# Lead section of phase 1: order of high and low products across neighbouring chunks, loading of chunk 0 and of x, warm-up count

A Trainium2 kernel in raw Bass, reviewed for correctness before it was run.

## The reference

~~~python
import numpy as np
import jax
import jax.numpy as jnp
def _softmax(x, axis=-1):
    return jax.nn.softmax(x, axis=axis)
def _gelu(x):
    return jax.nn.gelu(x, approximate=True)
def _silu(x):
    return jax.nn.silu(x)
def _sigmoid(x):
    return jax.nn.sigmoid(x)
def _layernorm(x, axis=-1, eps=1e-05):
    m = jnp.mean(x, axis=axis, keepdims=True)
    v = jnp.var(x, axis=axis, keepdims=True)
    return (x - m) / jnp.sqrt(v + eps)
def _scatter_add(tgt, idx, src, axis=0):
    return tgt.at[idx].add(src)
def _segment_sum(src, seg, n):
    return jax.ops.segment_sum(src, seg, n)
kernel_name = 'mk_adj_resnorm_d2_adj_r2_e39ee8'
def setup_inputs(seed: int=0):
    np.random.seed(seed)
    _w = jnp.asarray
    def _rec_inputs():
        import jax
        import jax.numpy as jnp
        _gk = jax.random.key(seed)
        x = -0.000929 + 1 * jax.random.normal(jax.random.fold_in(_gk, 1), (4096, 128), jnp.float32)
        _a = jax.random.bernoulli(jax.random.fold_in(_gk, 2), 0.00195312, (4096, 4096))
        _a = jnp.logical_or(_a, jnp.swapaxes(_a, -1, -2))
        _a = jnp.logical_or(_a, jnp.eye(4096, dtype=bool))
        _af = _a.astype(jnp.float32)
        _af = _af * jax.random.uniform(jax.random.fold_in(_gk, 3), (4096, 4096), jnp.float32, 0.05, 5.41998)
        adj = _af
        return (x, adj)
    x, adj = _rec_inputs()
    def _L0_gnn_setup():
        import jax, jax.numpy as jnp
        import numpy as np
        IN_F, OUT_F = (128, 128)
        R, LEV, N = (2, 2, 4096)
        JD = (R - 1) * LEV + 1
        key = jax.random.key(seed)
        ks = jax.random.split(key, 7)
        x = jax.random.normal(ks[0], (N, IN_F), dtype=jnp.float32)
        d_list = jax.random.uniform(ks[1], (JD, N), dtype=jnp.float32)
        U = jax.random.normal(ks[2], (N, N), dtype=jnp.float32)
        Vt = jax.random.normal(ks[3], (N, N), dtype=jnp.float32)
        bound = float(np.sqrt(6.0 / (IN_F + OUT_F)))
        weight = jax.random.uniform(ks[4], (IN_F, OUT_F), dtype=jnp.float32, minval=-bound, maxval=bound)
        filt = jax.random.uniform(ks[5], (JD, N), dtype=jnp.float32, minval=0.9, maxval=1.1)
        bias = jnp.zeros((OUT_F,), dtype=jnp.float32)
        return {'x': x, 'd_list': d_list, 'U': U, 'Vt': Vt, 'weight': weight, 'filt': filt, 'bias': bias}
    _L0_gnn_all = _L0_gnn_setup()
    _L0_gnn_in = {k: v for k, v in _L0_gnn_all.items() if k in ('d_list', 'weight', 'filt', 'bias')}
    del _L0_gnn_all
    def _L1_gnn_setup():
        import jax, jax.numpy as jnp
        import numpy as np
        N = 8192
        IN_DIM = 128
        OUT_DIM = 128
        def _message(X, A, W):
            deg = jnp.sum(A, axis=1, keepdims=True)
            A_norm = A / jnp.where(deg > 0, deg, 1.0)
            return A_norm @ X @ W
        key = jax.random.key(seed)
        k1, k2, k3, k4 = jax.random.split(key, 4)
        X = jax.random.normal(k1, (N, IN_DIM), dtype=jnp.float32)
        A = jax.random.uniform(k2, (N, N), dtype=jnp.float32)
        W_in = jax.random.normal(k3, (IN_DIM, OUT_DIM), dtype=jnp.float32) / np.sqrt(IN_DIM)
        W_out = jax.random.normal(k4, (IN_DIM, OUT_DIM), dtype=jnp.float32) / np.sqrt(IN_DIM)
        return {'X': X, 'A': A, 'W_in': W_in, 'W_out': W_out}
    _L1_gnn_all = _L1_gnn_setup()
    _L1_gnn_in = {k: v for k, v in _L1_gnn_all.items() if k in ('W_in', 'W_out')}
    del _L1_gnn_all
    return {'x': x, 'adj': adj, 'L0_gnn_d_list': _L0_gnn_in['d_list'], 'L0_gnn_weight': _L0_gnn_in['weight'], 'L0_gnn_filt': _L0_gnn_in['filt'], 'L0_gnn_bias': _L0_gnn_in['bias'], 'L1_gnn_W_in': _L1_gnn_in['W_in'], 'L1_gnn_W_out': _L1_gnn_in['W_out']}
def reference(x, adj, L0_gnn_d_list, L0_gnn_weight, L0_gnn_filt, L0_gnn_bias, L1_gnn_W_in, L1_gnn_W_out):
    import jax
    import jax.numpy as jnp
    def _L0_gnn_ref(x, d_list, U, Vt, weight, filt, bias):
        import jax, jax.numpy as jnp
        import numpy as np
        IN_F, OUT_F = (128, 128)
        R, LEV, N = (2, 2, 4096)
        JD = (R - 1) * LEV + 1
        xw = x @ weight
        Vxw = Vt @ xw
        scale = jnp.sum(d_list * filt * d_list, axis=0)
        out = U @ (scale[:, None] * Vxw)
        return out + bias
    def _L1_gnn_ref(X, A, W_in, W_out):
        import jax, jax.numpy as jnp
        import numpy as np
        N = 8192
        IN_DIM = 128
        OUT_DIM = 128
        def _message(X, A, W):
            deg = jnp.sum(A, axis=1, keepdims=True)
            A_norm = A / jnp.where(deg > 0, deg, 1.0)
            return A_norm @ X @ W
        X_in = _message(X, A, W_in)
        X_out = _message(X, A.T, W_out)
        return X_in + X_out
    x = _layernorm(x + _L0_gnn_ref(x, L0_gnn_d_list, adj, adj, L0_gnn_weight, L0_gnn_filt, L0_gnn_bias), axis=-1)
    x = _layernorm(x + _L1_gnn_ref(x, adj, L1_gnn_W_in, L1_gnn_W_out), axis=-1)
    return x
_drawn_inputs = setup_inputs
def setup_inputs(seed=0):
    import zlib
    import numpy as np
    out = dict(_drawn_inputs(seed))
    spreads = {'L0_gnn_bias': (0.0, 0.1)}
    factors = {}
    for name, (base, spread) in spreads.items():
        noise = np.random.default_rng([zlib.crc32(name.encode()), seed]).standard_normal(out[name].shape)
        drawn = base * np.exp(spread * noise) if base else spread * noise
        out[name] = jnp.asarray(drawn.astype(out[name].dtype))
    for name, factor in factors.items():
        out[name] = (out[name] * factor).astype(out[name].dtype)
    return out
~~~

## The kernel before

This version passed the check below.

~~~python
from contextlib import ExitStack
import concourse.bass as bass
from concourse import mybir
F32 = mybir.dt.float32
F32R = mybir.dt.float32r
BF16 = mybir.dt.bfloat16
ALU = mybir.AluOpType
ACT = mybir.ActivationFunctionType
AX_X = mybir.AxisListType.X
P = 128
TPB = 4
BLK = P * TPB
RING = 6
EPS = 1e-5
LINE = 4 * BLK
WARM = 16
LEAD = 4
def graph_kernel(nc, x_t, adj_b, adjT_b, coef_t, W0, bias, W_in, W_out, ident_d, out):
    NB = adj_b.shape[0]
    NT = NB * TPB
    KD = coef_t.shape[2]
    HB = NB // 2
    lead = [(J, I) for J in range(NB - 2) for I in range(LEAD)]
    lead += [(J, I) for I in range(LEAD) for J in (NB - 2, NB - 1)]
    phase1 = lead + [((I + 1 + k) % NB, I) for I in range(LEAD, NB) for k in range(NB)]
    phase2 = []
    for I in range(NB - 2, -1, -1):
        both, alone = list(range(NB - 1, I, -1)), list(range(I + 1)) if I < LEAD else []
        while both or alone:
            if alone:
                phase2.append((alone.pop(0), I))
            if len(both) > 1 or not alone:
                phase2.append((both.pop(0), I))
    z2_rows = [[("z2", I, J) for J in range(HB, NB)] for I in range(NB)]
    y_rows = [[("y", J, I) for J in range(I + 1)] for I in range(NB)]
    rest = [("z2", I, J) for I in range(NB - 1, -1, -1) for J in range(HB)] + sum(z2_rows[:HB], [])
    for I in range(HB):
        rest += y_rows[I] + z2_rows[HB + I]
    rest += sum(y_rows[HB:], [])
    N1 = len(phase1)
    N2 = N1 + len(phase2)
    N4 = N2 + len(rest)
    chunks = phase1 + phase2 + [c[1:] for c in rest]
    is_z2 = [False] * N2 + [c[0] == "z2" for c in rest]
    last1 = [max(n for n in range(N1) if chunks[n][1] == I) for I in range(NB)]
    x_from = [min(n for n in range(N1) if chunks[n][0] == J) for J in range(NB)]
    HELD = [N1 - 4, N1 - 3, N1 - 2]
    first2 = {I: min(N1 + k for k, c in enumerate(phase2) if c[1] == I) for I in range(NB - 1)}
    last2 = {I: N1 + k for k, (J, I) in enumerate(phase2) if J == I + 1}
    last4 = [n for n in range(N2, N4) if not is_z2[n] and chunks[n][0] == chunks[n][1]]
    last_z2 = [max(n for n in range(N2, N4) if is_z2[n] and chunks[n][1] == J) for J in range(NB)]
    last_sum = [max(n for n in range(N2, N4) if is_z2[n] and chunks[n][0] // HB == k) for k in range(2)]
    w_out_at = {last_z2[J] + (3 + J - HB if J >= HB else 2): J for J in range(NB)}
    w_in_at = {last4[I] + 3: I for I in range(NB - 1)}
    assert not set(w_out_at) & set(w_in_at)
    NAT_H, NAT_Y = {}, {}
    for k, n in enumerate(sorted(list(w_out_at) + list(w_in_at))):
        if n in w_out_at:
            NAT_H[w_out_at[n]] = 2 * NB - LEAD + k
        else:
            NAT_Y[w_in_at[n]] = 2 * NB - LEAD + k
    NAT_Y[NB - 1] = 4 * NB - LEAD - 1
    both = [n for n in range(N1, N2) if chunks[n][0] > chunks[n][1]]
    y_behind, y_rest = {}, list(both)
    for n in range(N1 + 3, N2):
        y_behind[n] = [m for m in y_rest if m <= n - (2 if n >= N1 + 6 else 3)]
        y_rest = y_rest[len(y_behind[n]):]
    y_at = {m: n for n in y_behind for m in y_behind[n]}
    save_at = {I: y_at.get(last2[I], N2 + 1) + (2 if I > NB - 4 else 3) for I in range(NB - 1)}
    turn1 = {28: 0}
    for I in range(1, NB - 1):
        turn1[LEAD * NB + I if I < LEAD else last1[I] + 2] = I
    v_from = {n + 2: turn1[n] for n in turn1}
    v_from[N1 + 1] = NB - 1
    diag1 = {last1[I] + 4: I for I in range(LEAD, NB - 1)}
    def held(n):
        return chunks[n][1] >= LEAD and (chunks[n][0] == chunks[n][1] or n in HELD)
    rank = {}
    def ranked(n):
        rank[n] = len(rank) + 1
    for n in range(N1):
        if not held(n):
            ranked(n)
        if n in diag1:
            ranked(last1[diag1[n]])
    for n in HELD + [N1 - 1]:
        ranked(n)
    for n in range(N1, N2):
        if n not in both:
            ranked(n)
        for m in y_behind.get(n, []):
            ranked(m)
    for n in y_rest + list(range(N2, N4)):
        ranked(n)
    parts = [TPB if n == 0 else 2 if n < LEAD * NB else 1 for n in range(N4)]
    order = sorted(rank, key=rank.get)
    slot_of, landed, landings = [], [], [0] * RING
    for n in range(N4):
        slot = n if n < RING else slot_of[order[n - RING]]
        landings[slot] += 16 if n else 0
        slot_of.append(slot)
        landed.append(landings[slot])
    def with_sums(n):
        J, I = chunks[n]
        return J <= I and I >= LEAD if n < N1 else n < N2 or is_z2[n]
    hi_at, lo_at = [], []
    hi_count = lo_count = 0
    for n in range(N4):
        hi_at.append([hi_count + (t if n < LEAD * NB or with_sums(n) else 0) + 1 for t in range(TPB)])
        lo_at.append([lo_count + t * parts[n] // TPB + 1 for t in range(TPB)])
        hi_count, lo_count = hi_at[n][-1], lo_at[n][-1]
    NAT_O = NB
    def o_saved(I):
        return 2 * NB - 1 - LEAD - I
    with ExitStack() as ctx:
        def sb(name, shape, dt=F32):
            return ctx.enter_context(nc.sbuf_tensor(name, shape, dt))
        def pb(name, banks):
            return ctx.enter_context(nc.psum_tensor(name, [P, banks, BLK], F32))
        def sem(name):
            return ctx.enter_context(nc.semaphore(name))
        CHUNK = 4 * TPB * BLK
        ring_at = nc.sbuf_top // LINE * LINE - 2 * RING * CHUNK
        raw, lo, hi = [], [], []
        for r in range(RING):
            at = ring_at + 2 * r * CHUNK
            raw.append(nc.alloc_sbuf_tensor_at(f"raw{r}", [P, TPB, BLK], F32, offset=at))
            lo.append(nc.alloc_sbuf_tensor_at(f"lo{r}", [P, TPB, BLK], F32R, offset=at))
            hi.append(nc.alloc_sbuf_tensor_at(f"hi{r}", [P, TPB, BLK], F32R, offset=at + CHUNK))
        pair_at = -(-nc.sbuf_base // LINE) * LINE
        sb("unused", [P, (pair_at - nc.sbuf_base) // 32 * 8])
        x_hi = sb("x_hi", [P, NT, P], F32R)
        x_lo = sb("x_lo", [P, NT, P], F32R)
        v_hi = sb("v_hi", [P, NT, P], F32R)
        v_lo = sb("v_lo", [P, NT, P], F32R)
        rows = sb("rows", [P, NT, P])
        part = sb("part", [P, NB - 1, BLK])
        turned = sb("turned", [P, 2, BLK])
        last_z2_turned = sb("last_z2_turned", [P, BLK])
        w0 = sb("w0", [P, P])
        w_in = sb("w_in", [P, P])
        w_out = sb("w_out", [P, P])
        ident = sb("ident", [P, P])
        bias_b = sb("bias_b", [P, P])
        coef = sb("coef", [P, 2, KD, NT])
        ctmp = sb("ctmp", [P, KD, NT])
        scale = sb("scale", [P, NT])
        sums = sb("sums", [P, 2, NT, NB])
        deg = sb("deg", [P, 2, NT])
        dtmp = sb("dtmp", [P, 3, NT])
        eps = sb("eps", [P, 1])
        stats = sb("stats", [P, TPB, 6])
        mv = sb("mv", [P, 2, TPB, 2])
        std = sb("std", [P, 2, TPB])
        rstd = sb("rstd", [P, 2, TPB])
        newt = sb("newt", [P, TPB])
        shift = sb("shift", [P, 2, TPB])
        warm = sb("warm", [P, BLK], BF16)
        assert nc.sbuf_base <= ring_at
        accA = pb("accA", 2)
        accB = pb("accB", 2)
        nat = pb("nat", 2)
        accC = pb("accC", 2)
        z_acc = [accA[:, 0], accA[:, 1], accC[:, 0], accC[:, 1]][:LEAD]
        z_acc += [accA[:, I % 2] for I in range(LEAD, NB)]
        z2_acc = [accC[:, 0], accC[:, 1], accB[:, 1], accB[:, 0]]
        s_x = [sem(f"x_loaded{b}") for b in range(NB)]
        s_early = sem("w0_and_coef_loaded")
        s_small = sem("small_loaded")
        s_piece = [sem(f"first_chunk_half_loaded{h}") for h in range(2)]
        s_raw = [sem(f"raw_loaded{r}") for r in range(RING)]
        s_st = sem("out_stored")
        s_warm = sem("warm_ready")
        s_xhi = sem("x_hi_ready")
        s_hi = sem("hi_ready")
        s_pool = sem("pool_step")
        s_xlo = sem("x_lo_ready")
        s_sc = sem("scale_ready")
        s_tz = sem("turned_by_act")
        s_vhi = sem("v_hi_ready")
        s_ys = sem("y_part_saved")
        s_std = sem("deviation_ready")
        s_lh = sem("last_half_turned")
        s_out = sem("out_ready")
        s_x0 = sem("parts_of_x_block_0_ready")
        s_lo = sem("lo_ready")
        s_v = sem("v_ready")
        s_os = sem("o_taken")
        s_ty = sem("turned_y_ready")
        s_nat = sem("nat_read")
        s_x1 = sem("x1_ready")
        s_var = sem("variance_ready")
        s_rs = sem("scale_shift_ready")
        s_fin = sem("last_tiles_ready")
        s_hl = sem("last_z2_added")
        s_dve = sem("dve_step")
        s_rel = sem("chunks_released")
        s_z1 = sem("z_done")
        s_o = sem("o_done")
        s_n = sem("nat_filled")
        last_bank = [accB[:, 0], accB[:, 1], accC[:, 0], accC[:, 1]]
        early = [(w0[:], W0), (coef[:], coef_t)]
        small = [(ident[:], ident_d),
                 (bias_b[:], bias.rearrange("(a f) -> a f", a=1).broadcast_to([P, P])),
                 (w_out[:], W_out), (w_in[:], W_in)]
        block = ctx.enter_context(nc.Block())
        def block_of(I):
            return slice(TPB * I, TPB * I + TPB)
        def store(queue, I, tiles):
            lo_t, hi_t = TPB * I + tiles[0], TPB * I + tiles[-1] + 1
            queue.dma_start(out[P * lo_t:P * hi_t, :].rearrange("(t p) f -> p t f", p=P),
                            rows[:, lo_t:hi_t, :]).then_inc(s_st, 16)
        def load_half(queue, h):
            J, I = chunks[0]
            at = slice(2 * h, 2 * h + 2)
            queue.dma_start(raw[0][:, at], adjT_b[J, I, :, at]).then_inc(s_piece[h], 16)
        @block.sync
        def _(sp):
            def load(n):
                if n >= RING:
                    sp.wait_ge(s_rel, n - RING + 1)
                a, b = chunks[n]
                src = adj_b if is_z2[n] else adjT_b
                sp.dma_start(raw[slot_of[n]][:], src[a, b]).then_inc(s_raw[slot_of[n]], 16)
            def load_x(b):
                sp.dma_start(rows[:, block_of(b)], x_t[:, block_of(b)]).then_inc(s_x[b], 16)
            load_x(0)
            for n in range(N4):
                for b in range(1, NB):
                    if n == x_from[b] - 1:
                        load_x(b)
                if n == 0:
                    load_half(sp, 0)
                else:
                    load(n)
                if 22 <= n < 22 + len(early):
                    dst, src = early[n - 22]
                    sp.dma_start(dst, src).then_inc(s_early, 16)
                if LEAD * NB + 4 <= n < LEAD * NB + 4 + len(small):
                    dst, src = small[n - LEAD * NB - 4]
                    sp.dma_start(dst, src).then_inc(s_small, 16)
                if n - 16 in last4:
                    r = last4.index(n - 16)
                    sp.wait_ge(s_out, r + 1)
                    store(sp, r, range(TPB))
            for r in range(NB - 1):
                if last4[r] + 16 >= N4:
                    sp.wait_ge(s_out, r + 1)
                    store(sp, r, range(TPB))
            sp.wait_ge(s_fin, 1)
            store(sp, NB - 1, range(0, 2))
            sp.wait_ge(s_st, 16 * (NB + 1))
        @block.scalar
        def _(act):
            def split(n):
                slot = slot_of[n]
                K, C = chunks[n]
                if n:
                    act.wait_ge(s_raw[slot], landed[n])
                if with_sums(n):
                    to = sums[:, 1 if is_z2[n] else 0]
                    for t in range(TPB):
                        nc.scalar.activation(hi[slot][:, t], raw[slot][:, t], ACT.Copy,
                                             accum_out=to[:, TPB * K + t, C:C + 1]).then_inc(s_hi, 1)
                elif n < LEAD * NB:
                    for t in range(TPB):
                        if n == 0:
                            act.wait_ge(s_piece[t // 2], 16)
                        nc.scalar.activation(hi[slot][:, t], raw[slot][:, t], ACT.Copy).then_inc(s_hi, 1)
                else:
                    nc.scalar.activation(hi[slot][:], raw[slot][:], ACT.Copy).then_inc(s_hi, 1)
            def turn_z(I):
                if I < LEAD:
                    act.wait_ge(s_rel, rank[last1[I]])
                else:
                    act.wait_ge(s_z1, I - LEAD + 1)
                if I >= 2:
                    act.wait_ge(s_n, I - 1)
                nc.scalar.activation(turned[:, I % 2], z_acc[I], ACT.Copy).then_inc(s_tz, 1)
            def v_first(I):
                if I == 0:
                    act.wait_ge(s_sc, 1)
                act.wait_ge(s_n, I + 1)
                for t in range(TPB):
                    row = TPB * I + t
                    last = nc.scalar.activation(v_hi[:, row], nat[:, I % 2, P * t:P * t + P], ACT.Identity,
                                                scale=scale[:, row:row + 1])
                last.then_inc(s_vhi, 1)
            def turn_h(J):
                act.wait_ge(s_rel, rank[last_z2[J]])
                if NAT_H[J] < 2 * NB - LEAD + 2:
                    act.wait_ge(s_x1, NB)
                act.wait_ge(s_n, NAT_H[J] - 1)
                nc.scalar.activation(last_z2_turned[:] if J == NB - 1 else turned[:, NAT_H[J] % 2], z2_acc[J % HB],
                                     ACT.Copy).then_inc(s_tz, 1)
            def save_y(I):
                act.wait_ge(s_rel, rank[last2[I]])
                act.wait_ge(s_os, o_saved(I))
                nc.scalar.activation(part[:, I], accA[:, I % 2], ACT.Copy).then_inc(s_ys, 1)
            def deviation(k):
                act.wait_ge(s_var, k + 1)
                nc.scalar.activation(std[:, k % 2], mv[:, k % 2, :, 1], ACT.Sqrt,
                                     bias=eps[:, 0:1]).then_inc(s_std, 1)
            def put_out(k, r, tiles):
                act.wait_ge(s_rs, k - NB + 1)
                for t in tiles:
                    row = TPB * r + t
                    last = nc.scalar.activation(rows[:, row], rows[:, row], ACT.Identity,
                                                bias=shift[:, k % 2, t:t + 1], scale=rstd[:, k % 2, t:t + 1])
                last.then_inc(s_out, 1)
            def x_first(b):
                act.wait_ge(s_x[b], 16)
                nc.scalar.activation(x_hi[:, block_of(b)], rows[:, block_of(b)], ACT.Copy).then_inc(s_xhi, 1)
            load_half(nc.scalar, 1)
            for n in range(N4):
                for b in range(1, NB):
                    if n == x_from[b] - 1:
                        x_first(b)
                split(n)
                if n in turn1:
                    turn_z(turn1[n])
                if n == N1:
                    turn_z(NB - 1)
                if n in v_from:
                    v_first(v_from[n])
                for I in range(NB - 1, -1, -1):
                    if n == (N1 + 4 if I == NB - 1 else last2[I] + (5 if I == NB - 2 else 4)):
                        deviation(NB - 1 - I)
                for I in range(NB - 2, -1, -1):
                    if n == save_at[I]:
                        save_y(I)
                if n - 1 in w_out_at:
                    turn_h(w_out_at[n - 1])
                for r in range(NB - 1):
                    if n == last4[r] + 8:
                        deviation(NB + r)
                for r in range(NB - 1):
                    if n == min(last4[r] + 10, N4 - 1):
                        put_out(NB + r, r, range(TPB))
            act.wait_ge(s_rel, rank[N4 - 1])
            act.wait_ge(s_n, NAT_Y[NB - 1] - 1)
            for at in (slice(0, P), slice(P, 4 * P)):
                nc.scalar.activation(turned[:, 1, at], accA[:, 1, at], ACT.Copy).then_inc(s_lh, 1)
            deviation(2 * NB - 1)
            act.wait_ge(s_fin, 2)
            store(nc.scalar, NB - 1, range(2, 4))
        @block.gpsimd
        def _(pool):
            for b in range(1, NB):
                pool.wait_ge(s_xhi, b)
                nc.gpsimd.tensor_tensor(x_lo[:, block_of(b)], rows[:, block_of(b)], x_hi[:, block_of(b)],
                                        ALU.subtract).then_inc(s_xlo, 1)
            pool.wait_ge(s_early, 16 * len(early))
            nc.gpsimd.tensor_tensor(ctmp[:], coef[:, 0], coef[:, 1], ALU.mult).then_inc(s_pool, 1)
            pool.wait_ge(s_pool, 1)
            nc.gpsimd.tensor_tensor(ctmp[:], ctmp[:], coef[:, 0], ALU.mult).then_inc(s_pool, 1)
            pool.wait_ge(s_pool, 2)
            for k in range(1, KD):
                to = s_sc if k == KD - 1 else s_pool
                first = ctmp[:, 0] if k == 1 else scale[:]
                nc.gpsimd.tensor_tensor(scale[:], first, ctmp[:, k], ALU.add).then_inc(to, 1)
                if k < KD - 1:
                    pool.wait_ge(s_pool, k + 2)
        @block.vector
        def _(dve):
            steps = [0]
            def then(ins):
                steps[0] += 1
                ins.then_inc(s_dve, 1)
                dve.wait_ge(s_dve, steps[0])
            def low(n):
                slot = slot_of[n]
                size = TPB // parts[n]
                for k in range(parts[n]):
                    at = slice(size * k, size * (k + 1))
                    dve.wait_ge(s_hi, hi_at[n][size * (k + 1) - 1])
                    nc.vector.tensor_tensor(lo[slot][:, at], raw[slot][:, at], hi[slot][:, at],
                                            ALU.subtract).then_inc(s_lo, 1)
            def x_start():
                dve.wait_ge(s_x[0], 16)
                nc.vector.tensor_copy(x_hi[:, block_of(0)], rows[:, block_of(0)]).then_inc(s_x0, 1)
                dve.wait_ge(s_x0, 1)
                nc.vector.tensor_tensor(x_lo[:, block_of(0)], rows[:, block_of(0)], x_hi[:, block_of(0)],
                                        ALU.subtract).then_inc(s_x0, 1)
            def inverse(k, at):
                a, b, c = dtmp[:, 0, at], dtmp[:, 1, at], dtmp[:, 2, at]
                then(nc.vector.tensor_reduce(a, sums[:, k, at], AX_X, ALU.add))
                then(nc.vector.tensor_scalar(b, a, 0.0, None, ALU.is_gt))
                then(nc.vector.tensor_tensor(c, a, b, ALU.mult))
                then(nc.vector.tensor_scalar(b, b, -1.0, 1.0, ALU.mult, ALU.add))
                then(nc.vector.tensor_tensor(a, b, c, ALU.add))
                then(nc.vector.reciprocal(deg[:, k, at], a))
            def biased(b):
                if b == 0:
                    dve.wait_ge(s_small, 16 * len(small))
                dve.wait_ge(s_xlo, NB - 1)
                for t in range(TPB * b, TPB * b + TPB):
                    last = nc.vector.tensor_tensor(rows[:, t], rows[:, t], bias_b[:], ALU.add)
                then(last)
            def v_block(I):
                dve.wait_ge(s_vhi, I + 1)
                for t in range(TPB):
                    row = TPB * I + t
                    last = nc.vector.scalar_tensor_tensor(v_lo[:, row], nat[:, I % 2, P * t:P * t + P],
                                                          scale[:, row:row + 1], v_hi[:, row], ALU.mult, ALU.subtract)
                last.then_inc(s_v, 1)
            def o_part(I):
                dve.wait_ge(s_rel, rank[last1[I]])
                nc.vector.tensor_copy(part[:, I], accB[:, I % 2]).then_inc(s_os, 1)
            def o_sum(I):
                u = 2 * NB - 1 - I
                if I >= LEAD - 2:
                    dve.wait_ge(s_n, u - 1)
                if I == NB - 1:
                    dve.wait_ge(s_v, NB)
                    dve.wait_ge(s_rel, rank[N1 - 1])
                    nc.vector.tensor_copy(turned[:, u % 2], accB[:, I % 2]).then_inc(s_os, 1)
                    return
                dve.wait_ge(s_o, NB - 1 - I)
                if I < LEAD:
                    of = accB[:, I % 2].rearrange("p (t n) -> p t n", t=TPB)
                    to = turned[:, u % 2].rearrange("p (t f) -> p t f", t=TPB)
                    for a in range(0, P, 32):
                        for b in range(0, P, 32):
                            last = nc.vector.transpose(to[b:b + 32, :, a:a + 32], of[a:a + 32, :, b:b + 32])
                    last.then_inc(s_os, 1)
                    return
                dve.wait_ge(s_os, o_saved(I) - 1)
                nc.vector.tensor_tensor(turned[:, u % 2], accB[:, I % 2], part[:, I], ALU.add).then_inc(s_os, 1)
            def moments(k, I, tiles):
                for t in tiles:
                    last = nc.vector.bn_stats(stats[:, t], rows[:, TPB * I + t])
                then(last)
                for t in tiles:
                    last = nc.vector.bn_aggr(mv[:, k % 2, t], stats[:, t])
                last.then_inc(s_var, 1)
            def inverse_std(k):
                dve.wait_ge(s_std, k + 1)
                r, var, q = rstd[:, k % 2], mv[:, k % 2, :, 1], newt[:]
                then(nc.vector.reciprocal(r, std[:, k % 2]))
                then(nc.vector.scalar_tensor_tensor(q, var, EPS, r, ALU.add, ALU.mult))
                then(nc.vector.scalar_tensor_tensor(q, q, -0.5, r, ALU.mult, ALU.mult))
                then(nc.vector.scalar_tensor_tensor(r, q, 1.5, r, ALU.add, ALU.mult))
            def x1_block(I):
                k = NB - 1 - I
                if I < LEAD:
                    dve.wait_ge(s_os, o_saved(I))
                    then(nc.vector.tensor_tensor(rows[:, block_of(I)], rows[:, block_of(I)],
                                                 turned[:, (NB + k) % 2].rearrange("p (t f) -> p t f", t=TPB), ALU.add))
                else:
                    dve.wait_ge(s_n, NAT_O + k + 1)
                    nc.vector.tensor_tensor(rows[:, block_of(I)], nat[:, k % 2].rearrange("p (t f) -> p t f", t=TPB),
                                            rows[:, block_of(I)], ALU.add).then_inc(s_nat, 1)
                    dve.wait_ge(s_nat, k + 1)
                moments(k, I, range(TPB))
            def x1_parts(I):
                k = NB - 1 - I
                inverse_std(k)
                for t in range(TPB):
                    last = nc.vector.tensor_scalar(rows[:, TPB * I + t], rows[:, TPB * I + t], mv[:, k % 2, t, 0:1],
                                                   rstd[:, k % 2, t:t + 1], ALU.subtract, ALU.mult)
                then(last)
                then(nc.vector.tensor_copy(x_hi[:, block_of(I)], rows[:, block_of(I)]))
                nc.vector.tensor_tensor(x_lo[:, block_of(I)], rows[:, block_of(I)], x_hi[:, block_of(I)],
                                        ALU.subtract).then_inc(s_x1, 1)
            def h_tile(J, t, bank):
                row = TPB * J + t
                return nc.vector.scalar_tensor_tensor(rows[:, row], bank[:, P * t:P * t + P], deg[:, 0, row:row + 1],
                                                      rows[:, row], ALU.mult, ALU.add)
            def h_block(J):
                dve.wait_ge(s_n, NAT_H[J] + 1)
                dve.wait_ge(s_x1, NB)
                for t in range(2 if J == NB - 1 else TPB):
                    last = h_tile(J, t, nat[:, NAT_H[J] % 2])
                last.then_inc(s_nat, 1)
            def y_sum(r):
                dve.wait_ge(s_rel, rank[last4[r]])
                dve.wait_ge(s_n, NAT_Y[r] - 1)
                nc.vector.tensor_tensor(turned[:, NAT_Y[r] % 2], accA[:, r % 2], part[:, r], ALU.add).then_inc(s_ty, 1)
            def update(r, t, bank):
                row = TPB * r + t
                return nc.vector.scalar_tensor_tensor(rows[:, row], bank[:, P * t:P * t + P], deg[:, 1, row:row + 1],
                                                      rows[:, row], ALU.mult, ALU.add)
            def out_block(k, r):
                e = NAT_Y[r]
                if k >= NB + 2:
                    dve.wait_ge(s_out, k - NB - 1)
                dve.wait_ge(s_n, e + 1)
                for t in range(TPB):
                    last = update(r, t, nat[:, e % 2])
                last.then_inc(s_nat, 1)
                dve.wait_ge(s_nat, e + 1 - NB)
                moments(k, r, range(TPB))
            def out_scale(k):
                inverse_std(k)
                nc.vector.scalar_tensor_tensor(shift[:, k % 2], mv[:, k % 2, :, 0], -1.0, rstd[:, k % 2],
                                               ALU.mult, ALU.mult).then_inc(s_rs, 1)
            nc.vector.memset(warm[:], 0.0).then_inc(s_warm, 1)
            then(nc.vector.memset(eps[:], EPS))
            for n in range(N4):
                if n == 0:
                    x_start()
                low(n)
                if n in v_from and n < N1:
                    v_block(v_from[n])
                for I in range(NB - 1):
                    if n == last1[I] + 7 and I >= LEAD:
                        o_part(I)
                if n >= 44 and (n - 44) % 3 == 0 and (n - 44) // 3 < NB:
                    biased((n - 44) // 3)
                if n == N1:
                    v_block(NB - 1)
                if n == N1 + 2:
                    o_sum(NB - 1)
                if n == N1 + 3:
                    x1_block(NB - 1)
                    o_sum(NB - 2)
                    x1_parts(NB - 1)
                if n == N1 + 4:
                    x1_block(NB - 2)
                if n == N1 + 5:
                    x1_parts(NB - 2)
                for I in range(NB - 3, -1, -1):
                    if n == last2[I] + (3 if I == NB - 3 else 2):
                        o_sum(I)
                    if n == last2[I] + 4:
                        x1_block(I)
                        x1_parts(I)
                if n == N2:
                    inverse(0, slice(0, NT))
                if n - 3 in w_out_at:
                    h_block(w_out_at[n - 3])
                for k in range(2):
                    if n == last_sum[k] + 1:
                        inverse(1, slice(HB * TPB * k, HB * TPB * (k + 1)))
                for r in range(NB - 1):
                    if n == last4[r] + 8:
                        out_scale(NB + r)
                    if n == last4[r] + 6:
                        out_block(NB + r, r)
                    if n == last4[r] + 3:
                        y_sum(r)
            r = NB - 1
            k = NB + r
            dve.wait_ge(s_out, k - NB - 1)
            for t in (2, 3):
                dve.wait_ge(s_n, NAT_Y[r] + t - 1)
                last = h_tile(r, t, nat[:, t % 2])
            last.then_inc(s_hl, 1)
            for t in range(TPB):
                dve.wait_ge(s_n, NAT_Y[r] + 2 + t + 1)
                if t == 2:
                    dve.wait_ge(s_hl, 1)
                last = update(r, t, last_bank[t])
            then(last)
            moments(k, r, range(TPB))
            inverse_std(k)
            for t in range(TPB):
                row = TPB * r + t
                last = nc.vector.tensor_scalar(rows[:, row], rows[:, row], mv[:, k % 2, t, 0:1],
                                               rstd[:, k % 2, t:t + 1], ALU.subtract, ALU.mult)
                if t % 2:
                    last.then_inc(s_fin, 1)
        @block.tensor
        def _(pe):
            def product(acc, r_hi, r_lo, K, n, first, last):
                h, l = hi[slot_of[n]], lo[slot_of[n]]
                def by_hi(t):
                    if t == 0 or hi_at[n][t] > hi_at[n][t - 1]:
                        pe.wait_ge(s_hi, hi_at[n][t])
                    nc.tensor.matmul(acc, r_hi[:, TPB * K + t], h[:, t], start=(first and t == 0), stop=False)
                    if n == 0 and t == 0:
                        pe.wait_ge(s_x0, 2)
                    elif n in x_from and t == 0:
                        pe.wait_ge(s_xlo, K)
                    nc.tensor.matmul(acc, r_lo[:, TPB * K + t], h[:, t], start=False, stop=False)
                def by_lo(t):
                    if t == 0 or lo_at[n][t] > lo_at[n][t - 1]:
                        pe.wait_ge(s_lo, lo_at[n][t])
                    return nc.tensor.matmul(acc, r_hi[:, TPB * K + t], l[:, t], start=False,
                                            stop=(last and t == TPB - 1))
                early = n == 0
                for t in range(TPB):
                    by_hi(t)
                    if early and t:
                        by_lo(t - 1)
                for t in range(TPB - 1 if early else 0, TPB):
                    mm = by_lo(t)
                return mm
            def room(e):
                if 2 <= e < NB + 2:
                    pe.wait_ge(s_v, e - 1)
                elif e >= NB + 2:
                    pe.wait_ge(s_nat, e - NB - 1)
            def by_rows(e, of, w, tiles=range(TPB)):
                room(e)
                for t in tiles:
                    to = slice(P * t, P * t + P)
                    mm = nc.tensor.matmul(nat[:, e % 2, to], of[:, to], w[:], start=True, stop=True)
                mm.then_inc(s_n, 1)
            def transposes(e):
                room(e)
                for t in range(TPB):
                    to = slice(P * t, P * t + P)
                    mm = nc.tensor.transpose(nat[:, e % 2, to], turned[:, e % 2, to], ident[:])
                mm.then_inc(s_n, 1)
            def turn_z(I):
                pe.wait_ge(s_tz, I + 1)
                if I == 0:
                    pe.wait_ge(s_early, 16 * len(early))
                by_rows(I, turned[:, I % 2], w0)
            def turn_o(I):
                pe.wait_ge(s_os, o_saved(I))
                if I == NB - 1:
                    pe.wait_ge(s_small, 16 * len(small))
                transposes(NAT_O + NB - 1 - I)
            def o_product(n, first, last):
                J, I = chunks[n]
                pe.wait_ge(s_v, J + 1)
                return product(accB[:, I % 2], v_hi, v_lo, J, n, first, last)
            def o_first(n):
                J, I = chunks[n]
                if J == 0 and I >= LEAD + 2:
                    pe.wait_ge(s_os, I - LEAD - 1)
                return o_product(n, J == 0, J == I)
            def y_product(n):
                J, I = chunks[n]
                pe.wait_ge(s_x1, NB - J)
                if J == NB - 1:
                    pe.wait_ge(s_tz, NB)
                    if I <= NB - 4:
                        pe.wait_ge(s_ys, NB - 3 - I)
                product(accA[:, I % 2], x_hi, x_lo, J, n, J == NB - 1, J == I + 1).then_inc(s_rel, 1)
            pe.wait_ge(s_warm, 1)
            for _ in range(WARM):
                nc.tensor.matmul(accB[:, 0], warm[:, 0:P], warm[:], start=True, stop=True)
            for n in range(N1):
                J, I = chunks[n]
                if n == 0:
                    pe.wait_ge(s_x0, 1)
                elif n in x_from:
                    pe.wait_ge(s_xhi, J)
                first = J == ((I + 1) % NB if I >= LEAD else 0)
                if first and I >= LEAD:
                    pe.wait_ge(s_tz, I - 1 if I - 2 >= LEAD else I % 2 + 1)
                mm = product(z_acc[I], x_hi, x_lo, J, n, first, n == last1[I])
                if I < LEAD or J > I:
                    mm.then_inc(s_rel, 1)
                elif J == I:
                    mm.then_inc(s_z1, 1)
                elif n not in HELD:
                    o_first(n).then_inc(s_rel, 1)
                if n in turn1:
                    turn_z(turn1[n])
                if n in diag1:
                    o_first(last1[diag1[n]]).then_inc(s_rel, 1)
            o_first(HELD[0]).then_inc(s_rel, 1)
            turn_z(NB - 1)
            o_first(HELD[1]).then_inc(s_rel, 1)
            o_first(HELD[2]).then_inc(s_rel, 1)
            o_first(N1 - 1).then_inc(s_rel, 1)
            for n in range(N1, N2):
                J, I = chunks[n]
                if n == first2[I]:
                    pe.wait_ge(s_os, o_saved(I + 2))
                mm = o_product(n, n == first2[I], n == last2[I])
                if n == last2[I]:
                    mm.then_inc(s_o, 1)
                elif J <= I:
                    mm.then_inc(s_rel, 1)
                if n == N1:
                    turn_o(NB - 1)
                for m in y_behind.get(n, []):
                    y_product(m)
                if n == N1 + 3:
                    turn_o(NB - 2)
                for I in range(NB - 3, LEAD - 1, -1):
                    if n == last2[I] + (3 if I == NB - 3 else 2):
                        turn_o(I)
            for m in y_rest:
                y_product(m)
            for n in range(N2, N4):
                if is_z2[n]:
                    I, J = chunks[n]
                    pe.wait_ge(s_x1, NB - I)
                    first = I == (NB - 1 if J < HB else 0)
                    if first and J in (HB - 2, HB - 1):
                        pe.wait_ge(s_os, o_saved(HB - 1 - J))
                    elif first and J >= HB:
                        pe.wait_ge(s_tz, NB + J - HB + 1)
                    product(z2_acc[J % HB], x_hi, x_lo, I, n, first, n == last_z2[J]).then_inc(s_rel, 1)
                else:
                    J, I = chunks[n]
                    if J == 0 and I < 2:
                        pe.wait_ge(s_ys, NB - 1)
                    elif J == 0:
                        pe.wait_ge(s_ty, I - 1)
                    product(accA[:, I % 2], x_hi, x_lo, J, n, J == 0, J == I).then_inc(s_rel, 1)
                if n in w_out_at:
                    J = w_out_at[n]
                    pe.wait_ge(s_tz, NB + J + 1)
                    if J < NB - 1:
                        by_rows(NAT_H[J], turned[:, NAT_H[J] % 2], w_out)
                    else:
                        by_rows(NAT_H[J], last_z2_turned, w_out, range(2))
                if n in w_in_at:
                    I = w_in_at[n]
                    pe.wait_ge(s_ty, I + 1)
                    by_rows(NAT_Y[I], turned[:, NAT_Y[I] % 2], w_in)
            pe.wait_ge(s_nat, NAT_Y[NB - 1] - NB)
            for t in (2, 3):
                to = slice(P * t, P * t + P)
                nc.tensor.matmul(nat[:, t % 2, to], last_z2_turned[:, to], w_out[:], start=True, stop=True).then_inc(s_n, 1)
            for t in range(TPB):
                to = slice(P * t, P * t + P)
                pe.wait_ge(s_lh, 1 if t == 0 else 2)
                nc.tensor.matmul(last_bank[t][:, to], turned[:, 1, to], w_in[:], start=True,
                                 stop=True).then_inc(s_n, 1)
def kernel(x, adj, L0_gnn_d_list, L0_gnn_weight, L0_gnn_filt, L0_gnn_bias, L1_gnn_W_in, L1_gnn_W_out):
    import numpy as np
    import concourse.bacc as bacc
    from concourse import mybir
    from concourse.bass_utils import run_bass_kernel_spmd
    x, adj = np.asarray(x), np.asarray(adj)
    N, F = x.shape
    NB, NT = N // BLK, N // P
    levels = [np.asarray(a).reshape(-1, NT, P).transpose(2, 0, 1) for a in (L0_gnn_d_list, L0_gnn_filt)]
    arrays = {
        "x_t": x.reshape(NT, P, F).transpose(1, 0, 2),
        "adj_b": adj.reshape(NB, TPB, P, NB, BLK).transpose(0, 3, 2, 1, 4),
        "adjT_b": adj.reshape(NB, BLK, NB, TPB, P).transpose(2, 0, 4, 3, 1),
        "coef_t": np.stack(levels, axis=1),
        "W0": np.asarray(L0_gnn_weight),
        "bias": np.asarray(L0_gnn_bias),
        "W_in": np.asarray(L1_gnn_W_in),
        "W_out": np.asarray(L1_gnn_W_out),
        "ident": np.eye(P, dtype=np.float32),
    }
    nc = bacc.Bacc("TRN2", target_bir_lowering=False, num_devices=1)
    named, args = {}, []
    for name, a in arrays.items():
        named[f"in_{name}"] = np.ascontiguousarray(a)
        args.append(nc.dram_tensor(f"in_{name}", a.shape, mybir.dt.from_np(a.dtype), kind="ExternalInput").ap())
    args.append(nc.dram_tensor("out", (N, F), mybir.dt.float32, kind="ExternalOutput").ap())
    graph_kernel(nc, *args)
    return run_bass_kernel_spmd(nc, [named], core_ids=[0]).results[0]["out"]
~~~

## The change

During the first 32 chunks the TensorE should not wait for the DVE's second low half of the chunk it is working on. Each chunk's last two low products are therefore moved behind the first high products of the next chunk, and the release of the chunk's ring slot moves with them. Chunk 0 is loaded by one ordinary DMA on the sync queue instead of two halves on two queues. x is laid out block by block in DRAM so that each block load is contiguous, and the warm-up is shortened to 13 matmuls.

~~~diff
--- before.py
+++ after.py
@@ -12,11 +12,11 @@
 BLK = P * TPB
 RING = 6
 EPS = 1e-5
 LINE = 4 * BLK
-WARM = 16
+WARM = 13
 LEAD = 4
-def graph_kernel(nc, x_t, adj_b, adjT_b, coef_t, W0, bias, W_in, W_out, ident_d, out):
+def graph_kernel(nc, x_b, adj_b, adjT_b, coef_t, W0, bias, W_in, W_out, ident_d, out):
     NB = adj_b.shape[0]
     NT = NB * TPB
     KD = coef_t.shape[2]
     HB = NB // 2
@@ -96,9 +96,9 @@
     order = sorted(rank, key=rank.get)
     slot_of, landed, landings = [], [], [0] * RING
     for n in range(N4):
         slot = n if n < RING else slot_of[order[n - RING]]
-        landings[slot] += 16 if n else 0
+        landings[slot] += 16
         slot_of.append(slot)
         landed.append(landings[slot])
     def with_sums(n):
         J, I = chunks[n]
@@ -166,9 +166,8 @@
         z2_acc = [accC[:, 0], accC[:, 1], accB[:, 1], accB[:, 0]]
         s_x = [sem(f"x_loaded{b}") for b in range(NB)]
         s_early = sem("w0_and_coef_loaded")
         s_small = sem("small_loaded")
-        s_piece = [sem(f"first_chunk_half_loaded{h}") for h in range(2)]
         s_raw = [sem(f"raw_loaded{r}") for r in range(RING)]
         s_st = sem("out_stored")
         s_warm = sem("warm_ready")
         s_xhi = sem("x_hi_ready")
@@ -209,12 +208,8 @@
         def store(queue, I, tiles):
             lo_t, hi_t = TPB * I + tiles[0], TPB * I + tiles[-1] + 1
             queue.dma_start(out[P * lo_t:P * hi_t, :].rearrange("(t p) f -> p t f", p=P),
                             rows[:, lo_t:hi_t, :]).then_inc(s_st, 16)
-        def load_half(queue, h):
-            J, I = chunks[0]
-            at = slice(2 * h, 2 * h + 2)
-            queue.dma_start(raw[0][:, at], adjT_b[J, I, :, at]).then_inc(s_piece[h], 16)
         @block.sync
         def _(sp):
             def load(n):
                 if n >= RING:
@@ -222,18 +217,15 @@
                 a, b = chunks[n]
                 src = adj_b if is_z2[n] else adjT_b
                 sp.dma_start(raw[slot_of[n]][:], src[a, b]).then_inc(s_raw[slot_of[n]], 16)
             def load_x(b):
-                sp.dma_start(rows[:, block_of(b)], x_t[:, block_of(b)]).then_inc(s_x[b], 16)
+                sp.dma_start(rows[:, block_of(b)], x_b[b]).then_inc(s_x[b], 16)
             load_x(0)
             for n in range(N4):
                 for b in range(1, NB):
                     if n == x_from[b] - 1:
                         load_x(b)
-                if n == 0:
-                    load_half(sp, 0)
-                else:
-                    load(n)
+                load(n)
                 if 22 <= n < 22 + len(early):
                     dst, src = early[n - 22]
                     sp.dma_start(dst, src).then_inc(s_early, 16)
                 if LEAD * NB + 4 <= n < LEAD * NB + 4 + len(small):
@@ -254,19 +246,16 @@
         def _(act):
             def split(n):
                 slot = slot_of[n]
                 K, C = chunks[n]
-                if n:
-                    act.wait_ge(s_raw[slot], landed[n])
+                act.wait_ge(s_raw[slot], landed[n])
                 if with_sums(n):
                     to = sums[:, 1 if is_z2[n] else 0]
                     for t in range(TPB):
                         nc.scalar.activation(hi[slot][:, t], raw[slot][:, t], ACT.Copy,
                                              accum_out=to[:, TPB * K + t, C:C + 1]).then_inc(s_hi, 1)
                 elif n < LEAD * NB:
                     for t in range(TPB):
-                        if n == 0:
-                            act.wait_ge(s_piece[t // 2], 16)
                         nc.scalar.activation(hi[slot][:, t], raw[slot][:, t], ACT.Copy).then_inc(s_hi, 1)
                 else:
                     nc.scalar.activation(hi[slot][:], raw[slot][:], ACT.Copy).then_inc(s_hi, 1)
             def turn_z(I):
@@ -310,9 +299,8 @@
                 last.then_inc(s_out, 1)
             def x_first(b):
                 act.wait_ge(s_x[b], 16)
                 nc.scalar.activation(x_hi[:, block_of(b)], rows[:, block_of(b)], ACT.Copy).then_inc(s_xhi, 1)
-            load_half(nc.scalar, 1)
             for n in range(N4):
                 for b in range(1, NB):
                     if n == x_from[b] - 1:
                         x_first(b)
@@ -562,32 +550,46 @@
                 if t % 2:
                     last.then_inc(s_fin, 1)
         @block.tensor
         def _(pe):
+            def by_hi(acc, r_hi, r_lo, K, n, t, first):
+                h = hi[slot_of[n]]
+                if t == 0 or hi_at[n][t] > hi_at[n][t - 1]:
+                    pe.wait_ge(s_hi, hi_at[n][t])
+                nc.tensor.matmul(acc, r_hi[:, TPB * K + t], h[:, t], start=(first and t == 0), stop=False)
+                if n == 0 and t == 0:
+                    pe.wait_ge(s_x0, 2)
+                elif n in x_from and t == 0:
+                    pe.wait_ge(s_xlo, K)
+                nc.tensor.matmul(acc, r_lo[:, TPB * K + t], h[:, t], start=False, stop=False)
+            def by_lo(acc, r_hi, K, n, t, last):
+                if t == 0 or lo_at[n][t] > lo_at[n][t - 1]:
+                    pe.wait_ge(s_lo, lo_at[n][t])
+                return nc.tensor.matmul(acc, r_hi[:, TPB * K + t], lo[slot_of[n]][:, t], start=False,
+                                        stop=(last and t == TPB - 1))
             def product(acc, r_hi, r_lo, K, n, first, last):
-                h, l = hi[slot_of[n]], lo[slot_of[n]]
-                def by_hi(t):
-                    if t == 0 or hi_at[n][t] > hi_at[n][t - 1]:
-                        pe.wait_ge(s_hi, hi_at[n][t])
-                    nc.tensor.matmul(acc, r_hi[:, TPB * K + t], h[:, t], start=(first and t == 0), stop=False)
-                    if n == 0 and t == 0:
-                        pe.wait_ge(s_x0, 2)
-                    elif n in x_from and t == 0:
-                        pe.wait_ge(s_xlo, K)
-                    nc.tensor.matmul(acc, r_lo[:, TPB * K + t], h[:, t], start=False, stop=False)
-                def by_lo(t):
-                    if t == 0 or lo_at[n][t] > lo_at[n][t - 1]:
-                        pe.wait_ge(s_lo, lo_at[n][t])
-                    return nc.tensor.matmul(acc, r_hi[:, TPB * K + t], l[:, t], start=False,
-                                            stop=(last and t == TPB - 1))
-                early = n == 0
                 for t in range(TPB):
-                    by_hi(t)
-                    if early and t:
-                        by_lo(t - 1)
-                for t in range(TPB - 1 if early else 0, TPB):
-                    mm = by_lo(t)
+                    by_hi(acc, r_hi, r_lo, K, n, t, first)
+                for t in range(TPB):
+                    mm = by_lo(acc, r_hi, K, n, t, last)
                 return mm
+            def lead_hi(n, t):
+                J, I = chunks[n]
+                by_hi(z_acc[I], x_hi, x_lo, J, n, t, J == 0)
+            def lead_lo(n, t):
+                J, I = chunks[n]
+                mm = by_lo(z_acc[I], x_hi, J, n, t, n == last1[I])
+                if t == TPB - 1:
+                    mm.then_inc(s_rel, 1)
+            def lead_product(n):
+                for t in range(TPB):
+                    lead_hi(n, t)
+                    if n == 0 and t:
+                        lead_lo(n, t - 1)
+                    if n >= 2 and t < 2:
+                        lead_lo(n - 1, t + 2)
+                for t in range(TPB - 1 if n == 0 else 0, TPB if n in (0, LEAD * NB - 1) else 2):
+                    lead_lo(n, t)
             def room(e):
                 if 2 <= e < NB + 2:
                     pe.wait_ge(s_v, e - 1)
                 elif e >= NB + 2:
@@ -639,18 +641,21 @@
                 if n == 0:
                     pe.wait_ge(s_x0, 1)
                 elif n in x_from:
                     pe.wait_ge(s_xhi, J)
-                first = J == ((I + 1) % NB if I >= LEAD else 0)
-                if first and I >= LEAD:
-                    pe.wait_ge(s_tz, I - 1 if I - 2 >= LEAD else I % 2 + 1)
-                mm = product(z_acc[I], x_hi, x_lo, J, n, first, n == last1[I])
-                if I < LEAD or J > I:
-                    mm.then_inc(s_rel, 1)
-                elif J == I:
-                    mm.then_inc(s_z1, 1)
-                elif n not in HELD:
-                    o_first(n).then_inc(s_rel, 1)
+                if I < LEAD:
+                    lead_product(n)
+                else:
+                    first = J == (I + 1) % NB
+                    if first:
+                        pe.wait_ge(s_tz, I - 1 if I - 2 >= LEAD else I % 2 + 1)
+                    mm = product(z_acc[I], x_hi, x_lo, J, n, first, n == last1[I])
+                    if J > I:
+                        mm.then_inc(s_rel, 1)
+                    elif J == I:
+                        mm.then_inc(s_z1, 1)
+                    elif n not in HELD:
+                        o_first(n).then_inc(s_rel, 1)
                 if n in turn1:
                     turn_z(turn1[n])
                 if n in diag1:
                     o_first(last1[diag1[n]]).then_inc(s_rel, 1)
@@ -725,9 +730,9 @@
     N, F = x.shape
     NB, NT = N // BLK, N // P
     levels = [np.asarray(a).reshape(-1, NT, P).transpose(2, 0, 1) for a in (L0_gnn_d_list, L0_gnn_filt)]
     arrays = {
-        "x_t": x.reshape(NT, P, F).transpose(1, 0, 2),
+        "x_b": x.reshape(NB, TPB, P, F).transpose(0, 2, 1, 3),
         "adj_b": adj.reshape(NB, TPB, P, NB, BLK).transpose(0, 3, 2, 1, 4),
         "adjT_b": adj.reshape(NB, BLK, NB, TPB, P).transpose(2, 0, 4, 3, 1),
         "coef_t": np.stack(levels, axis=1),
         "W0": np.asarray(L0_gnn_weight),
~~~

## The check

The check is the build for the chip, then a run in the instruction-level simulator with its race detector on. The run must end, and the outputs must be finite and agree with the reference within bounds. The ways it can end:

A. it passes
B. a data race: two accesses to the same memory (SBUF, PSUM or DRAM) that nothing orders, a PSUM bank conflict among them
C. a semaphore race: a wait that different increments can meet, or an increment or clear that is not ordered with a wait and can change what the wait sees
D. deadlock or hang: instructions wait on each other for ever, whether the build finds the cycle, the simulator stops, or the run times out
E. NaN or inf turns up in an output or on the way
F. wrong values: finite, but they differ from the reference by more than the check allows
G. a read of memory that was never written or still holds another tile's data, or an access out of bounds
H. the build refuses the kernel: no space, an operand or instruction that the hardware rules do not allow, or a check of the builder such as low-precision accumulation
I. the chip stops the program with an error

## The review, before the run

With NB = 8, TPB = 4 and LEAD = 4, the lead covers chunks 0 to 31, N1 is 64, and `last1` for I = 0..3 is 25, 27, 29, 31.

**Coverage of the reordered products (least trusted place).** Every low product must be issued exactly once.
- n = 0 issues hi0, hi1, lo0, hi2, lo1, hi3, lo2, and the tail `range(3, 4)` adds lo3.
- n = 1 skips the carry because of `n >= 2`, then issues lo0 and lo1.
- n = 2 issues hi0, lo(1,2), hi1, lo(1,3), hi2, hi3, lo(2,0), lo(2,1). The same pattern holds through n = 30.
- n = 31 carries lo(30,2) and lo(30,3), and its tail is `range(0, 4)`.

Nothing is dropped or repeated, and nothing is left over when n = 32 enters `product`.

**Release order and ring reuse.** `mm.then_inc(s_rel, 1)` sits on lo(n,3), the last read of both `hi` and `lo` of chunk n. The increments still come in the order 0..31, so `rank[n] = n + 1` remains true. `sp.wait_ge(s_rel, n - RING + 1)` therefore still means that chunk n-6 is finished before its slot is overwritten. Release is later by part of a chunk. Chunk n-6 is released while the PE is in chunk n-5, whose load was issued earlier on SP, so there is no cycle.

**PSUM groups.** The four `z_acc` entries of the lead lie in four different banks. `start` is set only for J == 0 and t == 0, which is hi(n,0) for n = 0..3, before any other product of that group. Chunks 24 and 25 share accA bank 0, but neither sets `start`, and lo(24,3) precedes lo(25,3). `stop` falls on lo(25,3), lo(27,3), lo(29,3) and lo(31,3), each the last write of its group.

**Readers of z.** `act.wait_ge(s_rel, rank[last1[I]])` asks for 26, 28, 30 and 32, which are exactly those matmuls. For I = 0, value 26 arrives inside PE chunk 26. That needs only hi(26,0..1) and the low parts of chunk 25, and ACT has already split 28 when it waits. The PE then takes `turn_z(0)` after chunk 28, with lo(28,2..3) still pending. Those are issued in chunk 29 and nothing on the way to `s_tz` depends on them. Reuse of accA bank 0 at n = 32 waits for `s_tz` 1, and bank 1 at n = 40 waits for 2.

**Semaphore targets.** `lo_at[n]` for a lead chunk after 0 is [c+1, c+1, c+2, c+2]. The carried lo(n-1,2) therefore waits for its own half, and lo(n-1,3) needs no further wait. Targets stay monotone on the PE. `s_xhi` is waited for before `lead_product(n)`, and `s_xlo` inside `by_hi` at t == 0. Both use J, and both are satisfied by ACT and Pool work that needs no release of chunk n-1.

**Chunk 0.** `landings[slot] += 16` now counts it, `load(0)` increments `s_raw[0]` by 16, and `split(0)` waits for `landed[0]` = 16. Later values on slot 0 shift by 16 on both sides. The next DMA into slot 0 waits for `s_rel` 1, so two loads never share that semaphore in flight. `s_piece` and `load_half` have no remaining use.

**x layout.** `x.reshape(NB, TPB, P, F).transpose(0, 2, 1, 3)[b]` gives [p, t, f] = x[(4b+t)·128+p, f], the same values as the old slice. Its shape [128, 4, 128] matches `rows[:, block_of(b)]`. The dict position is unchanged, so the positional arguments still match.

**Tail of phase 1.** For I >= 4 the branch keeps the old starts, waits and increments. `product` is never called for a chunk in `x_from`, since all of those are at most 25.

**Warm-up.** The 13 matmuls write only accB bank 0, whose first real user sets `start`.

**Numerics.** Only the fp32 accumulation order of a few products changes.

Chances: A 94%, B 1.5%, C 0.5%, D 1.5%, E 0.3%, F 1%, G 0.4%, H 0.6%, I 0.2%.

Forecast: A

## The result

The version passed the check. It also gave the right result on a Trainium2 chip.

## Which parts matter

Each of these was run through the same check:

- the change without its part at lines 643 to 729 (from `first = J == ((I + 1) % NB if I >= LEAD else 0)`) of the kernel before: was refused by the build ("AssertionError: in_.size() = 4096, out.size() = 65536 in_.shape = (32, 128), out.shape = (128, 4, 128) /   line 747, in kernel: graph_kernel(nc, *args) /   line 212, in graph_kernel: @block.sync")

## Why

The reordering in the lead holds because three counts still agree: each low product is issued once, each chunk releases once, and the releases keep their order.

**Each low product once.** In `lead_product`, chunk 0 issues lo0 to lo2 behind its own high products and lo3 in the tail. Chunk 1 carries nothing because of `if n >= 2 and t < 2`, and its tail issues lo0 and lo1. Chunks 2 to 30 first finish lo2 and lo3 of the chunk before, then issue their own lo0 and lo1. Chunk 31 does the same carry, and `TPB if n in (0, LEAD * NB - 1) else 2` gives it all four in the tail. With `n >= 1` as the guard, lo(0,2) and lo(0,3) would be added twice and chunk 0 released twice. Without 31 in the tail, lo(31,2) and lo(31,3) would be lost and `s_rel` would run one short from there on, so the ScalarE's last wait on it, for `rank[N4 - 1]`, could not be met.

**Ring reuse.** `lo` is allocated at the same offset as `raw`, so the load of chunk n+6 overwrites the bytes that lo(n,2) and lo(n,3) read. The release sits under `if t == TPB - 1`, on lo(n,3), the last reader of the slot. The Trainium skill's TensorE page says matmuls complete in program order, so this increment covers the earlier reads too. Releases come in the order 0 to 31, so `rank[n]` is still n + 1 and `sp.wait_ge(s_rel, n - RING + 1)` still means chunk n-6 is done. Left on lo(n,1), the increment would have allowed a load over data not yet read.

**No cycle.** For n from 2 to 31 the PE now needs hi(n,0) and hi(n,1) before it releases chunk n-1. The load of chunk n needs only the release of chunk n-6, which comes while the PE is in chunk n-5 or earlier.

**PSUM.** The four groups of the lead were open at once before the change too, chunk by chunk; now products of two of them also interleave within a chunk. The groups I = 0 to 3 sit in the four separate banks of `z_acc`. By the skill's PSUM page a starting matmul clears the written-bits of its whole bank on the 32-partition quadrants it writes, here all of them, so two of these groups in one bank could have lost a partial sum. Chunks 24 and 25 share a bank but belong to one group and start nothing.

**Readers of z.** `act.wait_ge(s_rel, rank[last1[I]])` asks for 26, 28, 30 and 32, the increments on lo(25,3), lo(27,3), lo(29,3) and lo(31,3). They moved with the last write.

**Low-half targets.** A lead chunk after 0 has `lo_at` of the form c+1, c+1, c+2, c+2, so the carried t = 2 product does its own wait.

**Chunk 0 and x.** `landings[slot] += 16` and `act.wait_ge(s_raw[slot], landed[n])` changed together, so slot 0's targets match its increments. `x_b[b]` has shape (128, 4, 128), as `rows[:, block_of(b)]` has.

**What the run with a part left out decides.** The part removed included the new host layout, so `x_b[b]` picked one partition of the old array. That is 32 × 128 = 4096 elements against 65536, and the build refused it. This shows that the host array and the DMA must change together. The build stopped in the sync block, so it says nothing of the new PE order.

**Not settled.** The lead reorder alone, the slips named above, the margin to the error bound and any gain in time were not run.

## On a chip

The version gave the right result on a Trainium2 chip, so no fault of ordering or of the written-bits showed there in what was run. Whether 13 warm-up matmuls are enough to lift the PE's clock gate is a matter of speed that the correctness check does not measure; the skill's TensorE page says the gate follows a free-running window of about 3.4 µs, so the effect can vary from run to run.

## The review in hindsight

The forecast of A was right. The step that decided it was the count of low products per chunk, including both edges ("n = 1 skips the carry because of `n >= 2`" and the tail of chunk 31). Next to it stood the finding that the increment on lo(n,3) keeps the order 0 to 31, so every `rank` target keeps its meaning. The review then carried that into the z readers with the values 26, 28, 30 and 32, and into the ring.

Two supports were left unsaid. The review calls lo(n,3) "the last read of both `hi` and `lo` of chunk n" but does not mention that `lo` and `raw` share an address, which is why an earlier release would be harmful at once. It also does not say that one increment covers the earlier reads only because matmuls finish in program order. Neither gap changes the conclusion.

Its x-layout check was sound: the run with the host layout left out failed on exactly that pairing of shapes.

## What to carry to other kernels

When work of one chunk is carried into the next, write out the issue list for the first two trips and the last one, and check that each product and each release appears exactly once. Check that the release moved with the last reader and that releases keep their order, because every later wait on that semaphore counts on that order. When accumulation groups start to interleave, check whether they lie in different PSUM banks; if they share a bank and a 32-partition quadrant, check that they use disjoint columns and that only the first matmul issued in that bank and quadrant starts (or, on trn2, that the region was set to 0 first and none of them starts). A changed DRAM layout and the DMA that indexes it must be changed and checked as a pair.
